# A change to a kernel

A Trainium2 kernel in raw Bass. Each change is traced through the code before it is run; then its result is given, and at the end why.

## The inputs

The reference program's inputs, by name, type and shape:

~~~text
x: float32 [8, 100, 512]
ctx_2048: float32 [8, 361, 512]
mask_BxSxS2_ff0: float32 [8, 100, 361]
L0_xattn_decay: float32 []
L0_xattn_W_in: float32 [512, 512]
L0_xattn_b_in: float32 [512]
L0_xattn_W_out: float32 [512, 512]
L0_xattn_b_out: float32 [512]
L0_xattn_gamma: float32 [512]
L0_xattn_beta: float32 [512]
L0_ffn_w1: float32 [2048, 512]
L0_ffn_w2: float32 [512, 2048]
L0_ffn_gamma: float32 [512]
L1_xattn_wq: float32 [512, 512]
L1_xattn_bq: float32 [512]
L1_xattn_wk: float32 [512, 512]
L1_xattn_bk: float32 [512]
L1_xattn_wv: float32 [512, 512]
L1_xattn_bv: float32 [512]
L1_xattn_wo: float32 [512, 512]
L1_xattn_bo: float32 [512]
L1_ffn_gate_w: float32 [8, 512]
L1_ffn_gate_b: float32 [8]
L1_ffn_bias: float32 [8]
L1_ffn_w1: float32 [8, 352, 512]
L1_ffn_b1: float32 [8, 352]
L1_ffn_w2: float32 [8, 512, 352]
L1_ffn_b2: float32 [8, 512]
~~~

## The kernel

This version passes the check below. Parts that the changes do not touch are left out, as marked.

~~~python
from contextlib import ExitStack
import concourse.bass as bass
from concourse import mybir
ALU = mybir.AluOpType
ACT = mybir.ActivationFunctionType
AX = mybir.AxisListType
F32 = mybir.dt.float32
F32R = mybir.dt.float32r
BF16 = mybir.dt.bfloat16
FP8 = mybir.dt.float8e4
I32 = mybir.dt.int32
B, S, D = 8, 100, 512
T = 361
P = 128
KC = D // P
NT = 3
TC = -(-T // NT)
TP = 364
HEADS, HD = 16, 32
HPC = P // HD
VW = HEADS * HD
FF = 2048
FC = FF // P
NW = 4
WP = D * FF // P // NW
E, EH = 8, 352
EC = 118
EHP = 3 * EC
TOPK = 2
NBLK = (B * S * TOPK + E * (P - 1)) // P
ZW = D + E + 8
C_TOK = D + E
LN_EPS, RMS_EPS = 1e-5, 1e-6
MAGIC = 1.5 * 2.0 ** 23
QMAX = 127.0
def block_kernel(nc, x, ctxT, mask, decay, win, b_in, wout, b_out, gamma0, beta0, w1, w2, gammaf,
                 wq, bq, wk, bk, wv, bv, wo, bo, gate_w, gate_b, gate_bias, ew1, eb1, ew2, out):
    with ExitStack() as whole:
        def sb(stack, name, shape, dt=F32):
            return stack.enter_context(nc.sbuf_tensor(name, shape, dt))
        sems = {}
        def sem(name):
            if name not in sems:
                sems[name] = whole.enter_context(nc.semaphore(name))
            return sems[name]
        credited = ("g1", "g2", "gelu", "hq0", "hq1", "hqT0", "k_copied", "oQT", "oQb",
                    "o_norm", "o_back", "oT_out", "summ_used", "t1", "t2", "v_copied", "v_mm", "x1", "x2", "x3",
                    *(f"{name}{r}" for name in ("p_copied", "p_turned") for r in range(2)),
                    *(f"{name}{r}" for name in ("exp", "masked", "score") for r in range(HPC)))
        def after(count):
            return count + 1
        summ_dram = nc.dram_tensor("summary_rows", [B, D], F32, kind="Internal").ap()
        slots_in = nc.dram_tensor("slots_in", [NBLK * P, ZW], F32, kind="Internal").ap()
        sums_out = nc.dram_tensor("sums_out", [B * S + P, D], F32, kind="Internal").ap()
        swo_dram = nc.dram_tensor("wo_scales", [D], F32, kind="Internal").ap()
        CT = sb(whole, "CT", [P, B, KC * TP])
        VS = sb(whole, "VS", [P, B * NT * VW])
        XR = sb(whole, "XR", [P, B, D])
# ... lines 59 to 61 left out
        before = sb(whole, "before", [P, P])
        zeros = sb(whole, "zeros", [P, ZW // 2])
        cols = sb(whole, "cols", [P, 48])
        ps = whole.enter_context(nc.psum_tensor("ps", [P, 8, 512], F32))
        def vs(b):
            return VS[:, bass.ds(b * (NT * VW), NT * VW)]
        a = ExitStack()
        wkH, wkL = sb(a, "wkH", [P, KC, D], F32R), sb(a, "wkL", [P, KC, D], F32R)
# ... lines 70 to 91 left out
        asum = sb(a, "asum", [P, 2, NW])
        wsc = sb(a, "wsc", [P, 2, 4])
        cw, krow = h[:, 0:TP], h[:, TP:2 * TP]
        junk = [h[:, (2 + i) * TP:(2 + i) * TP + T] for i in range(3)]
        summ, boutB = xq[0:B, :], y[0:B, :]
        a.close()
        def stage(i):
            at = 2 * NT * VW + (i % NW) * WP
            return VS[:, at:at + WP]
        bb = ExitStack()
        staging = ExitStack()
        wst = sb(staging, "wst", [P, 2, KC, D])
        wstb = sb(staging, "wstb", [P, 2, KC, D], BF16)
        qn = sb(bb, "qn", [P, 2, KC, S])
        maskS = sb(bb, "maskS", [P, 2, T + 1])
        sN = sb(bb, "sN", [P, HPC, TP])
        pE = sb(bb, "pE", [P, HPC, NT * TC + 1])
        pT = sb(bb, "pT", [P, 2 * KC, NT, S])
        sums, oTs = sb(bb, "sums", [P, 2, HEADS]), sb(bb, "oTs", [P, KC, S])
        nmx = sb(bb, "nmx", [P, HEADS])
        oN = sb(bb, "oN", [P, D])
        oQb = sb(bb, "oQb", [P, D], BF16)
        oQT = sb(bb, "oQT", [P, KC, S], BF16)
        g2 = sb(bb, "g2", [P, D])
        xq2b = sb(bb, "xq2b", [P, D], BF16)
        xq2T = oQT
        xbo = sb(bb, "xbo", [P, D])
        y2 = sb(bb, "y2", [P, D])
        sxB = sb(bb, "sxB", [P, S])
        t1 = sb(bb, "qt", [P, KC, S])
        swqB, bqB = sb(bb, "swqB", [P, KC, S]), sb(bb, "bqB", [P, KC, S])
        bvB, boB, swoB = sb(bb, "bvB", [P, D]), sb(bb, "boB", [P, D]), sb(bb, "swoB", [P, D])
        wqT = sb(bb, "wqT", [P, 2, KC, D], BF16)
        wsm = sb(bb, "wsm", [P, 4, 2, KC])
        bqS = sb(bb, "bqS", [P, KC])
        st6b, mvb = sb(bb, "st6b", [P, 6]), sb(bb, "mvb", [P, 2])
        tb = sb(bb, "tb", [P, 24])
        rinv = sb(bb, "rinv", [P, HEADS])
        bb.close()
        staging.close()
        cc = ExitStack()
        z, zT = sb(cc, "z", [P, B, ZW]), sb(cc, "zT", [P, 2, KC, S])
        st6c, mvc = sb(cc, "st6c", [P, B, 6]), sb(cc, "mvc", [P, B, 2])
        rsc = sb(cc, "rsc", [P, 2, B])
        gwT, gbB = sb(cc, "gwT", [P, KC, E]), sb(cc, "gbB", [P, 2, E])
        sc, sc2, cand = (sb(cc, n_, [P, B, E]) for n_ in ("sc", "sc2", "cand"))
        hot = sb(cc, "hot", [P, 3, B, E])
        best = sb(cc, "best", [P, 2, B])
        first_ = sb(cc, "first", [P, 2, B])
        iot = sb(cc, "iot", [P, B, E])
        gate = sb(cc, "gate", [P, 4, B])
# ... lines 143 to 154 left out
        C_MAGIC, C_NMAGIC, C_HALF, C_DEC, C_K, C_SUM = 0, 1, 2, 3, 4, 5
        C_EXP = 6
        def batches(eng, body):
            body(0, 0, 0, True, False)
            with eng.Fori(0, B // 2 - 1) as it:
                body(it * 2 + 1, 1, it, False, False)
                body(it * 2 + 2, 0, it + 1, False, False)
            body(B - 1, 1, B // 2 - 1, False, True)
        def passes(eng, body):
            with eng.Fori(0, B - 1) as b:
                body(b, False)
            body(B - 1, True)
        def blocks(body):
            for s in range(NBLK + 1):
                body(s, s % 2, s // 2)
        def started(s):
            return s > 0
        def within(s, ahead):
            return s + ahead < NBLK
        def block_expert(engine, s):
            return nc.values_load(blk_x[0:1, bass.ds(s, 1)], engines=[engine], min_val=0, max_val=E - 1,
                                  skip_runtime_bounds_check_because="it is a count held to E - 1 when made")
        def chain(eng, name, per):
            class Chain:
                def turn(self, t):
                    self.base, self.k = t * per, 0
                def __call__(self, ins, by_itself=False):
                    self.k += 1
                    ins.then_inc(sem(name), 1)
                    if by_itself:
                        alone(eng, (name, self.base + self.k))
                    else:
                        eng.wait_ge(sem(name), self.base + self.k)
                def end(self):
                    assert self.k == per, (name, self.k)
            return Chain()
        TURN = 2
        def groups_mixed(groups):
            return groups + 2
        def behind(b, i, first):
            if i >= 0:
                return b, i
            return None if first else (b - 1, i + HEADS)
        def read_by_heads(eng, b):
            for r in range(HPC):
                eng.wait_ge(sem(f"score{r}"), after((b + 1) * KC))
        def alone(eng, *waits):
            for name, v in waits:
                eng.wait_ge(sem(name), v)
            eng.sem_inc(sem("gone_on"), 1)
        block = whole.enter_context(nc.Block())
        @block.sync
        def _(sp):
            sp.dma_start(cols[:, C_DEC:C_DEC + 1], decay.partition_broadcast(P)).then_inc(sem("biases_in"), 16)
            sp.dma_start(biases[:, 0, :], b_in).then_inc(sem("biases_in"), 16)
            sp.dma_start(biases[:, 1, :], bk).then_inc(sem("biases_in"), 16)
            sp.dma_start(CT[:, 0, :], ctxT[0]).then_inc(sem("ctx_in0"), 16)
            sp.dma_start(stage(0), wk).then_inc(sem("stage_in0"), 16)
            sp.dma_start(stage(1), wv).then_inc(sem("stage_in1"), 16)
            for c in range(2):
                sp.dma_start(stage(2 + c), w1[c]).then_inc(sem(f"stage_in{2 + c}"), 16)
            for b in range(1, B):
                sp.dma_start(CT[:, b, :], ctxT[b]).then_inc(sem(f"ctx_in{b}"), 16)
# ... lines 218 to 223 left out
            sp.dma_start(XR[0:S], x).then_inc(sem("vec_in"), 16)
            for t, src in ((gamma0B, gamma0), (beta0B, beta0), (gammafB, gammaf)):
                sp.dma_start(t[0:S, :], src.partition_broadcast(S)).then_inc(sem("vec_in"), 16)
            for c in range(NW):
                sp.wait_ge(sem("ternary"), c + 1)
                sp.dma_start(stage(2 + c), w2[c]).then_inc(sem(f"stage_in{(2 + c) % NW}"), 16)
            sp.wait_ge(sem("consts"), 1)
            for i in range(NBLK // 4):
                sp.dma_start(slots_in[i * 4 * P:(i + 1) * 4 * P].rearrange("(p r) (q c) -> p (r q) c", r=4, q=2),
                             zeros[:].unsqueeze(1).to_broadcast([P, 8, ZW // 2])).then_inc(sem("slots_zero"), 16)
            sp.wait_ge(sem("summ_ready"), 1)
            sp.dma_start(summ_dram, summ).then_inc(sem("scratch_out"), 16)
# ... lines 236 to 242 left out
            sp.dma_start(bqS[:], bq).then_inc(sem("wqo_in"), 16)
            for t, src in ((bvB, bv), (boB, bo)):
                sp.dma_start(t[0:S, :], src.partition_broadcast(S)).then_inc(sem("bvo_in"), 16)
            sp.wait_ge(sem("wscale"), 1)
            sp.dma_start(swo_dram.rearrange("(j p) -> p j", p=P), wsm[:, 1, 1, :], allow_slow_non_contiguous=True)\
# ... lines 248 to 252 left out
            def expert_loads(b, j, more):
                read_by_heads(sp, b)
                sp.dma_start(CT[:, b, 0:KC * EH], ew1[b]).then_inc(sem("experts_in"), 16)
                sp.wait_ge(sem("mixed"), groups_mixed((b + 1) * KC))
                sp.dma_start(vs(b)[0:EC, 0:3 * D], ew2[b]).then_inc(sem("experts_in"), 16)
                if more:
                    sp.wait_ge(sem("mask_used"), b + 1)
                    sp.dma_start(maskS[0:S, j, 0:T], mask[b + 2]).then_inc(sem(f"mask_in{j}"), 16)
# ... lines 261 to 272 left out
            def load_block(s):
                sp.dma_start(xin[:, s % 2], slots_in[s * P:(s + 1) * P]).then_inc(sem(f"x_in{s % 2}"), 16)
# ... lines 275 to 284 left out
        def _(g):
            n = [0]
            def step(ins):
                n[0] += 1
                ins.then_inc(sem("pool_setup"), 1)
                g.wait_ge(sem("pool_setup"), n[0])
# ... lines 291 to 299 left out
            g.wait_ge(sem("consts"), 1)
            def rsqrt(dst, src, tmp, eps, tag, count, width=1):
                g.tensor_scalar(tmp, src, eps, None, ALU.add).then_inc(sem(tag + "_t"), 1)
                g.wait_ge(sem(tag + "_t"), count)
                half = cols[0:S, C_HALF:C_HALF + 1]
                half = half if width == 1 else half.to_broadcast([S, width])
                return g.tensor_tensor(dst, tmp, half, ALU.pow)
            g.wait_ge(sem("mv_all"), B)
            rsqrt(rs0[0:S, :], mv0[0:S, :, 1], rs0[0:S, :], LN_EPS, "rs_all", 1, B).then_inc(sem("rs_all"), 1)
            def norms(b):
# ... lines 310 to 321 left out
                g.tensor_tensor(tk[0:S, 7:8], tk[0:S, 3:4], tk[0:S, 6:7], ALU.mult).then_inc(sem("uscale"), 1)
            def body(b, last):
                alone(g, ("h_round", b + 1), ("t2", after(b * 2)))
                g.tensor_scalar(hq[0:S, FF // 2:], h[0:S, FF // 2:], -MAGIC, 1.0, ALU.add, ALU.mult)\
                 .then_inc(sem("hq1"), 1)
                if not last:
                    norms(b + 1)
            g.wait_ge(sem("vec_in"), 64)
# ... lines 330 to 334 left out
            for i in range(HPC):
                g.memset(pE[0:S, i, T:NT * TC + 1], 0.0).then_inc(sem("pool_setup"), 1)
            def rstd_b(b):
                alone(g, ("mvB", b + 1))
                rsqrt(tb[0:S, 1:2], mvb[0:S, 1:2], tb[0:S, 0:1], LN_EPS, "rsB_t", b + 1).then_inc(sem("rsB"), 1)
            def with_bo(b):
                g.wait_ge(sem("x3"), after(b))
                g.tensor_tensor(xbo[0:S], XR[0:S, b, :], boB[0:S], ALU.add).then_inc(sem("xbo"), 1)
            def body(b, j, u, first, last):
                if not first:
                    with_bo(b - 1)
                if not last:
                    rstd_b(b + 1)
            rstd_b(0)
# ... lines 349 to 383 left out
        def _(act):
# ... lines 385 to 387 left out
            act.wait_ge(sem("stage_in0"), 16)
            act.copy(wkH[:].rearrange("p k n -> p (k n)"), stage(0)).then_inc(sem("wkvH"), 1)
            act.wait_ge(sem("stage_in1"), 16)
            act.copy(wvH[:].rearrange("p k n -> p (k n)"), stage(1)).then_inc(sem("wkvH"), 1)
            act.wait_ge(sem("consts"), 1)
            def high_context(b):
                act.copy(cxH[:].rearrange("p k t -> p (k t)"), CT[:, b, :]).then_inc(sem("cxH"), 1)
            for w in range(2):
                for c in range(NW):
# ... lines 397 to 407 left out
                for c in range(NW):
                    act.activation(stage(2 + c), stage(2 + c), ACT.Identity, bias=cols[:, C_MAGIC:C_MAGIC + 1],
                                   scale=wsc[:, w, 2:3]).then_inc(sem("w_round"), 1)
            def body(b, last):
                for m in range(KC):
                    if m == KC - 1:
                        act.wait_ge(sem("t1"), after(b + 1))
                        act.copy(xqT[:].rearrange("p k s -> p (k s)"), ps[:, 6, 0:KC * S // 2].bitcast(BF16))\
                           .then_inc(sem("xqT"), 1)
                    alone(act, ("k_mm", b * KC + m + 1))
# ... lines 418 to 422 left out
                for m in range(4):
                    act.wait_ge(sem("g1"), after(b * 4 + m + 1))
                    act.activation(h[0:S, m * 512:(m + 1) * 512], ps[0:S, 2 + m, :], ACT.Gelu,
                                   scale=tk[0:S, 12:13]).then_inc(sem("gelu"), 1)
                for half in range(2):
                    act.wait_ge(sem("t2"), after(b * 2 + 1 + half))
                    act.copy(hqT[:, half * 8:half * 8 + 8, :].rearrange("p k s -> p (k s)"),
                             ps[:, 6 + half, 0:4 * S].bitcast(BF16)).then_inc(sem("hqT0"), 1)
                if not last:
                    alone(act, ("v_mm", after((b + 1) * NT)))
                    high_context(b + 1)
            passes(act, body)
            act.wait_ge(sem("hqT0"), after(2 * B))
            act.copy(cols[:, 21:22], cols[:, 0:1]).then_inc(sem("a_done"), 1)
            act.wait_ge(sem("a_done"), 4)
            act.wait_ge(sem("wscale"), 2)
            for w in range(2):
                for j in range(KC):
                    act.activation(wst[:, w, j, :], wst[:, w, j, :], ACT.Identity, bias=cols[:, C_MAGIC:C_MAGIC + 1],
                                   scale=wsm[:, 2, w, j:j + 1]).then_inc(sem("wq_round"), 1)
            for i in range(0, 8, 2):
                act.wait_ge(sem("wq_t"), i + 1)
                act.copy(wqT[:, i // KC, i % KC, :], ps[:, i, 0:D // 2].bitcast(BF16)).then_inc(sem("wqT_act"), 1)
            def turned_x(b):
                act.wait_ge(sem("xq2_t"), b + 1)
                act.copy(xq2T[:].rearrange("p k s -> p (k s)"), ps[:, 7, 0:KC * S // 2].bitcast(BF16))\
                   .then_inc(sem("xq2T"), 1)
            def turned_o(b):
                act.wait_ge(sem("oq_t"), b + 1)
                act.copy(oQT[:].rearrange("p k s -> p (k s)"), ps[:, 7, 0:KC * S // 2].bitcast(BF16))\
                   .then_inc(sem("oQT"), 1)
            def copy_turned(bt, ht):
                r, n = ht % 2, bt * 8 + ht // 2
                act.wait_ge(sem(f"p_turned{r}"), after(n + 1))
                act.wait_ge(sem("mixed"), groups_mixed(bt * KC + ht // HPC - 1))
                act.copy(pT[0:TC, ht % (2 * HPC)].rearrange("p c s -> p (c s)"), ps[0:TC, 4 + r, 0:NT * S])\
                   .then_inc(sem(f"p_copied{r}"), 1)
            def body(b, j, u, first, last):
                for h_ in range(HEADS):
                    g, q = h_ // HPC, h_ % HPC
                    act.wait_ge(sem(f"masked{q}"), after(b * KC + g + 1))
                    if not (first and g == 0):
                        act.wait_ge(sem(f"p_turned{h_ % 2}"), after(b * 8 + h_ // 2 - 1))
                    act.activation(pE[0:S, q, 0:T], sN[0:S, q, 0:T], ACT.Exp, scale=-1.0, bias=nmx[0:S, h_:h_ + 1],
                                   accum_out=sums[0:S, j, h_:h_ + 1]).then_inc(sem(f"exp{q}"), 1)
                    at_turn = behind(b, h_ - TURN, first)
                    if at_turn:
                        copy_turned(*at_turn)
                    if h_ == 1 and not last:
                        turned_x(b + 1)
                    if h_ == 3 and not first:
                        rows_out(b - 1)
                    if h_ == 11 and not first:
                        turned_o(b - 1)
            def rows_out(b):
                act.wait_ge(sem("mixed"), groups_mixed((b + 1) * KC))
                act.wait_ge(sem("o_back"), after(b))
                act.copy(oTs[:].rearrange("p k s -> p (k s)"), ps[:, 6, 0:KC * S]).then_inc(sem("oT_out"), 1)
            act.wait_ge(sem("wq_t"), 8)
            turned_x(0)
            batches(act, body)
            for ht in range(HEADS - TURN, HEADS):
                copy_turned(B - 1, ht)
            rows_out(B - 1)
            turned_o(B - 1)
            act.wait_ge(sem("oQT"), after(B))
            act.copy(cols[:, 21:22], cols[:, 1:2]).then_inc(sem("b_done"), 1)
            act.wait_ge(sem("b_done"), 4)
            for b in range(B):
                act.wait_ge(sem("z_t"), b + 1)
                act.copy(zT[:, b % 2].rearrange("p k s -> p (k s)"), ps[:, b % 2, 0:KC * S]).then_inc(sem("zT"), 1)
            act.wait_ge(sem("gap"), 1)
            act.activation(gate[0:S, 1], gate[0:S, 0], ACT.Exp).then_inc(sem("gap_exp"), 1)
            def step(s, j, u):
                if started(s):
                    act.wait_ge(sem("h_turned"), s)
                    act.copy(hTe[0:EC, 1 - j].rearrange("p c s -> p (c s)"), ps[0:EC, 5 - j, 0:3 * P])\
                       .then_inc(sem("hT"), 1)
                if within(s, 0):
                    act.wait_ge(sem("h_biased"), s + 1)
                    act.activation(hs[:, j, 0:EH], hb[:, j], ACT.Silu).then_inc(sem("h_act"), 1)
                if started(s):
                    act.wait_ge(sem("y_mm"), s)
                    if s > 2:
                        act.wait_ge(sem(f"y_out{1 - j}"), 16 * ((s - 1) // 2))
                    act.wait_ge(sem("x_taken"), s)
                    act.activation(yb[:, 1 - j], ps[:, 7 - j, :], ACT.Copy, scale=share[:, s - 1:s])\
                       .then_inc(sem("y_copied"), 1)
# ... lines 511 to 513 left out
        def _(pe):
            for name in credited:
                pe.sem_inc(sem(name), 1)
            pe.sem_inc(sem("mixed"), 2)
            pe.wait_ge(sem("consts"), 1)
            def weight_total(w):
                pe.wait_ge(sem("abs_sum"), NW * (w + 1))
                pe.matmul(ps[:, 5, w * NW:(w + 1) * NW], ones[:, :], asum[:, w, :], start=True, stop=True)\
                  .then_inc(sem("pe_once"), 1)
# ... lines 523 to 537 left out
            def keys(b, m):
                if m < 2:
                    pe.wait_ge(sem("v_copied"), after(b * NT))
                else:
                    pe.wait_ge(sem("k_copied"), after(b * KC + m - 1))
                n = 0
                for wt, cx in ((wkH, cxH), (wkL, cxH), (wkH, cxL)):
                    for k in range(KC):
                        mm = pe.matmul(ps[:, m % 2, 0:TP], wt[:, k, m * P:(m + 1) * P], cx[:, k, :],
                                       start=(n == 0), stop=(n == 3 * KC - 1))
                        n += 1
                mm.then_inc(sem("k_mm"), 1)
            def values(b, c):
                if c < 2:
                    pe.wait_ge(sem("k_copied"), after(b * KC + c + 3))
                else:
                    pe.wait_ge(sem("v_copied"), after(b * NT + 1))
                n = 0
                for cx, wt in ((cxH, wvH), (cxH, wvL), (cxL, wvH)):
                    for k in range(KC):
                        mm = pe.matmul(ps[0:TC, c % 2, :], cx[:, k, c * TC:(c + 1) * TC], wt[:, k, :],
                                       start=(n == 0), stop=(n == 3 * KC - 1))
                        n += 1
                mm.then_inc(sem("v_mm"), 1)
            def body(b, last):
                pe.wait_ge(sem("cxL"), b + 1)
                for m in range(KC - 1):
# ... lines 565 to 567 left out
                for k in range(KC):
                    mm = pe.transpose(ps[:, 6, k * S // 2:(k + 1) * S // 2].bitcast(BF16), xqb[0:S, k * P:(k + 1) * P],
                                      identb[0:S, 0:S])
                mm.then_inc(sem("t1"), 1)
                keys(b, KC - 1)
                alone(pe, ("xqT", b + 1), ("ternary", NW), ("gelu", after(b * 4)))
# ... lines 574 to 582 left out
                pe.wait_ge(sem("x2"), after(b))
                for half in range(2):
                    for k in range(8):
                        mm = pe.transpose(ps[:, 6 + half, k * S // 2:(k + 1) * S // 2].bitcast(BF16),
                                          hq[0:S, (half * 8 + k) * P:(half * 8 + k + 1) * P], identb[0:S, 0:S])
                    mm.then_inc(sem("t2"), 1)
                values(b, 2)
                alone(pe, ("hqT0", after(b * 2 + 2)), ("ternary", 2 * NW))
                for k in range(FC):
                    mm = pe.matmul(ps[0:S, 7, :], hqT[:, k, :], w2q[:, k * D:(k + 1) * D],
                                   start=(k == 0), stop=(k == FC - 1))
                mm.then_inc(sem("g2"), 1)
            passes(pe, body)
            pe.wait_ge(sem("x2"), after(B))
            pe.matmul(ps[:, 0, 0:1], ones[:, :], ones[:, 0:1], start=True, stop=True).then_inc(sem("a_done"), 1)
            pe.wait_ge(sem("a_done"), 4)
            for i in range(8):
                w, k = divmod(i, KC)
                pe.wait_ge(sem("wq_b"), (w + 1) * KC)
                for j in range(KC):
                    mm = pe.transpose(ps[:, i, j * P // 2:(j + 1) * P // 2].bitcast(BF16),
                                      wstb[:, w, j, k * P:(k + 1) * P], identb[:, :])
                mm.then_inc(sem("wq_t"), 1)
            pe.wait_ge(sem("wqT_act"), 4)
            pe.wait_ge(sem("wqT_dve"), 4)
            def turn_rows(src, name, b):
                for k in range(KC):
                    mm = pe.transpose(ps[:, 7, k * S // 2:(k + 1) * S // 2].bitcast(BF16), src[0:S, k * P:(k + 1) * P],
                                      identb[0:S, 0:S])
                mm.then_inc(sem(name), 1)
            def queries(b):
                pe.wait_ge(sem("xq2T"), b + 1)
                pe.transpose(ps[:, 7, KC * S:(KC + 1) * S], tb[0:S, 4:5].to_broadcast([S, P]), ident[0:S, 0:S])
                for m in range(KC):
                    for k in range(KC):
                        mm = pe.matmul(ps[:, 7, m * S:(m + 1) * S], wqT[:, 0, k, m * P:(m + 1) * P], xq2T[:, k, :],
                                       start=(k == 0), stop=(k == KC - 1))
                mm.then_inc(sem("q_mm"), 1)
            def out_rows(b):
                pe.wait_ge(sem("oQT"), after(b + 1))
                for k in range(KC):
                    mm = pe.matmul(ps[0:S, 7, :], oQT[:, k, :], wqT[:, 1, k, :], start=(k == 0), stop=(k == KC - 1))
                mm.then_inc(sem("wo_mm"), 1)
            def scores(b, g):
                if g == 0:
                    pe.wait_ge(sem("q_ready"), b + 1)
                for r in range(HPC):
                    pe.wait_ge(sem(f"masked{r}"), after(b * KC + g))
                for r in range(HPC):
                    at = slice(r * HD, (r + 1) * HD)
                    pe.matmul(ps[0:S, r, 0:T], qn[at, b % 2, g, :], CT[at, b, g * TP:g * TP + T], start=True, stop=True)\
                      .then_inc(sem(f"score{r}"), 1)
            def turn_head(b, h_):
                r, n = h_ % 2, b * 8 + h_ // 2
                pe.wait_ge(sem(f"exp{h_ % HPC}"), after(b * KC + h_ // HPC + 1))
                pe.wait_ge(sem(f"p_copied{r}"), after(n))
                for c in range(NT):
                    mm = pe.transpose(ps[0:TC, 4 + r, c * S:(c + 1) * S], pE[0:S, h_ % HPC, c * TC:(c + 1) * TC],
                                      ident[0:S, 0:S])
                mm.then_inc(sem(f"p_turned{r}"), 1)
            def mix_group(b, g):
                for r in range(2):
                    pe.wait_ge(sem(f"p_copied{r}"), after(b * 8 + 2 * g + 2))
                if g == 0:
                    pe.wait_ge(sem("oT_out"), after(b))
                for c in range(NT):
                    for r in range(HPC):
                        at = c * VW + (g * HPC + r) * HD
                        mm = pe.matmul(ps[r * HD:(r + 1) * HD, 6, g * S:(g + 1) * S], vs(b)[0:TC, at:at + HD],
                                       pT[0:TC, (g * HPC + r) % (2 * HPC), c, :], start=(c == 0), stop=(c == NT - 1))
                mm.then_inc(sem("mixed"), 1)
            def rows_back(b):
                pe.wait_ge(sem("oT_out"), after(b + 1))
                if b < B - 2:
                    pe.wait_ge(sem("q_ready"), b + 3)
                pe.wait_ge(sem("x3"), after(b))
                for k in range(KC):
                    mm = pe.transpose(ps[0:S, 7, k * P:(k + 1) * P], oTs[:, k, :], ident[:, :])
                mm.then_inc(sem("o_back"), 1)
            def body(b):
                for h_ in range(HEADS):
                    g = h_ // HPC
                    if h_ % HPC == 0:
                        if g < KC - 1:
                            scores(b, g + 1)
                        elif b < B - 1:
                            scores(b + 1, 0)
                    turn_head(b, h_)
                    if h_ % HPC == 1 and b * KC + g:
                        mix_group(*divmod(b * KC + g - 1, KC))
                    if h_ == 0 and b < B - 1:
                        pe.wait_ge(sem("xq2b"), b + 2)
                        pe.wait_ge(sem("x3"), after(b - 1))
                        turn_rows(xq2b, "xq2_t", b + 1)
                    if h_ == 2 and b < B - 1:
                        queries(b + 1)
                    if h_ == 4 and b:
                        rows_back(b - 1)
                    if h_ == 9 and b:
                        pe.wait_ge(sem("oQb"), after(b))
                        turn_rows(oQb, "oq_t", b - 1)
                    if h_ == 11 and b:
                        out_rows(b - 1)
            pe.wait_ge(sem("xq2b"), 1)
            turn_rows(xq2b, "xq2_t", 0)
            queries(0)
            scores(0, 0)
            for b in range(B):
                body(b)
            mix_group(B - 1, KC - 1)
            rows_back(B - 1)
            pe.wait_ge(sem("oQb"), after(B))
            turn_rows(oQb, "oq_t", B - 1)
            out_rows(B - 1)
            pe.wait_ge(sem("x3"), after(B))
            pe.matmul(ps[:, 0, 0:1], ones[:, :], ones[:, 0:1], start=True, stop=True).then_inc(sem("b_done"), 1)
            pe.wait_ge(sem("b_done"), 4)
            pe.wait_ge(sem("experts_in"), 32 * E)
            pe.wait_ge(sem("c_in"), 64)
            for b in range(B + 1):
                if b < B:
                    pe.wait_ge(sem("z"), b + 1)
                    for k in range(KC):
                        mm = pe.transpose(ps[:, b % 2, k * S:(k + 1) * S], z[0:S, b, k * P:(k + 1) * P],
                                          ident[0:S, 0:S])
                    mm.then_inc(sem("z_t"), 1)
                if b:
                    pe.wait_ge(sem("zT"), b)
                    for k in range(KC):
                        mm = pe.matmul(ps[0:S, 2, (b - 1) * E:b * E], zT[:, (b - 1) % 2, k, :], gwT[:, k, :],
                                       start=(k == 0), stop=(k == KC - 1))
                    mm.then_inc(sem("logit"), 1)
            pe.wait_ge(sem("hot"), 1)
            both = hot[0:S, 2].rearrange("p b e -> p (b e)")
            pe.matmul(ps[0:S, 3, 0:B * E], before[0:S, 0:S], both, start=True, stop=False)
            for d in range(1, B):
                pe.matmul(ps[0:S, 3, d * E:B * E], ones[0:S, 0:S], both[:, 0:(B - d) * E],
                          start=False, stop=(d == B - 1))
# ... lines 721 to 723 left out
            def turn_x(s, j, u):
                pe.wait_ge(sem(f"x_in{j}"), u * 16 + 16)
                for k in range(KC):
                    mm = pe.transpose(ps[:, j, k * P:(k + 1) * P], xin[:, j, k * P:(k + 1) * P], ident[:, :])
                mm.then_inc(sem("x_turned"), 1)
            def step(s, j, u):
                if within(s, 0):
                    e = block_expert(mybir.EngineType.PE, s)
                    pe.wait_ge(sem("xT"), s + 1)
                    for k in range(KC):
                        mm = pe.matmul(ps[:, 2 + j, 0:EH], xT[:, j, k, :], CT[:, e, k * EH:(k + 1) * EH],
                                       start=(k == 0), stop=(k == KC - 1))
                    mm.then_inc(sem("h_mm"), 1)
                if started(s):
                    pe.wait_ge(sem("h_act"), s)
                    for c in range(3):
                        mm = pe.transpose(ps[0:EC, 5 - j, c * P:(c + 1) * P], hs[:, 1 - j, c * EC:(c + 1) * EC], ident[:, :])
                    mm.then_inc(sem("h_turned"), 1)
                if within(s, 1):
                    turn_x(s + 1, 1 - j, u + j)
                if started(s):
                    e = block_expert(mybir.EngineType.PE, s - 1)
                    pe.wait_ge(sem("hT"), s)
                    for c in range(3):
                        mm = pe.matmul(ps[:, 7 - j, :], hTe[0:EC, 1 - j, c, :], vs(e)[0:EC, c * D:(c + 1) * D],
                                       start=(c == 0), stop=(c == 2))
                    mm.then_inc(sem("y_mm"), 1)
# ... lines 751 to 754 left out
        def _(dve):
            ch = once = chain(dve, "dve_once", 0)
            ch.turn(0)
            ch(dve.memset(krow, 1.0))
# ... lines 759 to 782 left out
            def w_scale(w):
                dve.wait_ge(sem("pe_once"), 2 * w + 2)
                ch(dve.tensor_reduce(wsc[:, w, 0:1], ps[:, 5, w * NW:(w + 1) * NW], AX.X, ALU.add))
                ch(dve.tensor_scalar(wsc[:, w, 1:2], wsc[:, w, 0:1], 1.0 / (D * FF), 1e-5, ALU.mult, ALU.max))
                dve.reciprocal(wsc[:, w, 2:3], wsc[:, w, 1:2]).then_inc(sem("w_scale"), 1)
            def ternary(w):
                dst = (w1q, w2q)[w]
                for c in range(NW):
                    dve.wait_ge(sem("w_round"), NW * w + c + 1)
                    ch(dve.tensor_scalar(stage(2 + c), stage(2 + c), MAGIC - 1.0, MAGIC + 1.0, ALU.max, ALU.min))
                    dve.tensor_scalar(dst[:, c * WP:(c + 1) * WP], stage(2 + c), MAGIC, None, ALU.subtract,
                                      saturate=False).then_inc(sem("ternary"), 1)
            dve.wait_ge(sem("pe_once"), 1)
            dve.tensor_tensor(xm[:], ps[:, 7, 0:KC * B].rearrange("p (k b) -> p k b", k=KC),
                              biases[:, 2, :].unsqueeze(2).to_broadcast([P, KC, B]), ALU.add).then_inc(sem("xm"), 1)
            w_scale(0)
            ternary(0)
# ... lines 800 to 806 left out
            def low_context(b):
                dve.wait_ge(sem("cxH"), b + 1)
                dve.tensor_tensor(cxL[:].rearrange("p k t -> p (k t)"), CT[:, b, :],
                                  cxH[:].rearrange("p k t -> p (k t)").bitcast(F32), ALU.subtract)\
                   .then_inc(sem("cxL"), 1)
# ... lines 812 to 815 left out
            dve.wait_ge(sem("rs_all"), 1)
            chr_, ch = chain(dve, "dve_rows", 8), chain(dve, "dve_a", 7)
            def rows(b):
                chr_.turn(b)
# ... lines 820 to 833 left out
            def ffn_rows(b):
# ... lines 835 to 848 left out
                chr_(dve.tensor_scalar(xq[0:S], y[0:S], tk[0:S, 11:12], MAGIC, ALU.mult, ALU.add))
                dve.wait_ge(sem("t1"), after(b))
                dve.tensor_scalar(xqb[0:S], xq[0:S], MAGIC, None, ALU.subtract).then_inc(sem("xqb"), 1)
                chr_.end()
            def body(b, last):
                ch.turn(b)
                xr = XR[0:S, b, :]
# ... lines 856 to 871 left out
                dve.tensor_scalar(hq[0:S, 0:FF // 2], h[0:S, 0:FF // 2], MAGIC, None, ALU.subtract)\
                   .then_inc(sem("hq0"), 1)
                for c in range(NT):
                    if c == NT - 1 and not last:
                        rows(b + 1)
                    dve.wait_ge(sem("v_mm"), after(b * NT + c + 1))
                    dve.tensor_copy(vs(b)[0:TC, c * VW:(c + 1) * VW], ps[0:TC, c % 2, :]).then_inc(sem("v_copied"), 1)
                if not last:
                    low_context(b + 1)
                ch(dve.tensor_scalar(tk[0:S, 22:23], tk[0:S, 19:20], wsc[0:S, 1, 1:2], 1.0 / QMAX, ALU.mult, ALU.mult))
                if not last:
                    ffn_rows(b + 1)
                dve.wait_ge(sem("g2"), after(b + 1))
# ... lines 885 to 891 left out
            dve.tensor_copy(cols[:, 22:23], cols[:, 0:1]).then_inc(sem("a_done"), 1)
            dve.wait_ge(sem("a_done"), 4)
            ch = once
            dve.wait_ge(sem("wqo_in"), 48)
            for w in range(2):
                for j in range(KC):
                    ins = dve.tensor_reduce(wsm[:, 0, w, j:j + 1], wst[:, w, j, :], AX.X, ALU.max,
                                            apply_absolute_value=True)
            ch(ins)
            dve.tensor_scalar(wsm[:, 1], wsm[:, 0], 1.0 / QMAX, 1e-8, ALU.mult, ALU.max).then_inc(sem("wscale"), 1)
            dve.wait_ge(sem("wscale"), 1)
            dve.reciprocal(wsm[:, 2], wsm[:, 1]).then_inc(sem("wscale"), 1)
            dve.wait_ge(sem("wqo_in"), 48)
            inv = float(HD) ** -0.5
            for m in range(KC):
                dve.tensor_scalar(swqB[:, m, :], ones[:, 0:S], wsm[:, 1, 0, m:m + 1], inv, ALU.mult, ALU.mult)
                ch(dve.tensor_scalar(bqB[:, m, :], ones[:, 0:S], bqS[:, m:m + 1], inv, ALU.mult, ALU.mult))
            for i in range(8):
                dve.wait_ge(sem("wq_round"), i + 1)
                dve.tensor_scalar(wstb[:, i // KC, i % KC, :], wst[:, i // KC, i % KC, :], MAGIC, None, ALU.subtract)\
                   .then_inc(sem("wq_b"), 1)
            for i in range(1, 8, 2):
                dve.wait_ge(sem("wq_t"), i + 1)
                dve.tensor_copy(wqT[:, i // KC, i % KC, :], ps[:, i, 0:D // 2].bitcast(BF16)).then_inc(sem("wqT_dve"), 1)
            dve.wait_ge(sem("bvo_in"), 48)
            chp, chf = chain(dve, "dve_prep", 9), chain(dve, "dve_finish", 7)
            def row_scale(ch, rows, am, scale, inv_):
                ch(dve.tensor_reduce(am, rows, AX.X, ALU.max, apply_absolute_value=True))
                ch(dve.tensor_scalar(scale, am, 1.0 / QMAX, 1e-8, ALU.mult, ALU.max))
                ch(dve.reciprocal(inv_, scale))
            def prep_stats(b, j):
                chp.turn(b)
                chp(dve.bn_stats(st6b[0:S], XR[0:S, b, :]), True)
                dve.bn_aggr(mvb[0:S], st6b[0:S]).then_inc(sem("mvB"), 1)
            def prep_norm(b, j):
                dve.wait_ge(sem("rsB"), b + 1)
                chp(dve.tensor_scalar(g2[0:S], XR[0:S, b, :], mvb[0:S, 0:1], tb[0:S, 1:2], ALU.subtract, ALU.mult))
            def prep_scale(b, j):
                row_scale(chp, g2[0:S], tb[0:S, 3:4], tb[0:S, 4:5], tb[0:S, 5:6])
            def prep_round(b, j):
                chp(dve.tensor_scalar(g2[0:S], g2[0:S], tb[0:S, 5:6], MAGIC, ALU.mult, ALU.add))
                dve.tensor_scalar(xq2b[0:S], g2[0:S], MAGIC, None, ALU.subtract).then_inc(sem("xq2b"), 1)
            def prep_rescale(b, j):
                dve.wait_ge(sem("q_mm"), b + 1)
                chp(dve.tensor_copy(sxB[:], ps[:, 7, KC * S:(KC + 1) * S]))
                chp(dve.tensor_tensor(t1[:], ps[:, 7, 0:KC * S].rearrange("p (k s) -> p k s", k=KC),
                                      sxB[:].unsqueeze(1).to_broadcast([P, KC, S]), ALU.mult))
            def prep_bias(b, j):
                chp(dve.tensor_tensor(t1[:], t1[:], swqB[:], ALU.mult))
                dve.tensor_tensor(qn[:, j], t1[:], bqB[:], ALU.add).then_inc(sem("q_ready"), 1)
                chp.end()
            def finish1(b, j):
                chf.turn(b)
                dve.wait_ge(sem("o_back"), after(b + 1))
                chf(dve.reciprocal(rinv[0:S], sums[0:S, j]))
                dve.tensor_tensor(oN[0:S].rearrange("p (h w) -> p h w", h=HEADS),
                                  ps[0:S, 7, :].rearrange("p (h w) -> p h w", h=HEADS),
                                  rinv[0:S].unsqueeze(2).to_broadcast([S, HEADS, HD]), ALU.mult).then_inc(sem("o_norm"), 1)
            def finish2(b, j):
                dve.wait_ge(sem("o_norm"), after(b + 1))
                chf(dve.tensor_tensor(oN[0:S], oN[0:S], bvB[0:S], ALU.add))
            def finish3(b, j):
                row_scale(chf, oN[0:S], tb[0:S, 6:7], tb[0:S, 7:8], tb[0:S, 8:9])
            def finish4(b, j):
                chf(dve.tensor_scalar(oN[0:S], oN[0:S], tb[0:S, 8:9], MAGIC, ALU.mult, ALU.add))
                dve.tensor_scalar(oQb[0:S], oN[0:S], MAGIC, None, ALU.subtract).then_inc(sem("oQb"), 1)
            def finish5(b, j):
                dve.wait_ge(sem("wo_mm"), b + 1)
                chf(dve.scalar_tensor_tensor(out=y2[0:S], in0=ps[0:S, 7, :], scalar=tb[0:S, 7:8], in1=swoB[0:S],
                                             op0=ALU.mult, op1=ALU.mult))
                chf.end()
                dve.wait_ge(sem("xbo"), b + 1)
                dve.tensor_tensor(XR[0:S, b, :], y2[0:S], xbo[0:S], ALU.add).then_inc(sem("x3"), 1)
            def body(b, j, u, first, last):
                dve.wait_ge(sem(f"mask_in{j}"), 16 * u + 16)
                for h_ in range(HEADS):
                    q, n = h_ % HPC, b * KC + h_ // HPC
                    alone(dve, (f"score{q}", after(n + 1)), (f"exp{q}", after(n)))
                    dve.tensor_tensor_reduce(out=sN[0:S, q, 0:T], in0=ps[0:S, q, 0:T], in1=maskS[0:S, j, 0:T],
                                             scale=-1.0, scalar=3.4e38, op0=ALU.add, op1=ALU.min,
                                             accum_out=nmx[0:S, h_:h_ + 1]).then_inc(sem(f"masked{q}"), 1)
                    if not first and h_ in finish_at:
                        finish_at[h_](b - 1, 1 - j)
                    if not last and h_ in prep_at:
                        prep_at[h_](b + 1, 1 - j)
                dve.tensor_copy(cols[:, 24:25], cols[:, 0:1]).then_inc(sem("mask_used"), 1)
            finish_at = {9: finish1, 10: finish2, 11: finish3, 12: finish4, 15: finish5}
            prep_at = {0: prep_stats, 1: prep_norm, 2: prep_scale, 3: prep_round, 6: prep_rescale, 7: prep_bias}
            for step in prep_at.values():
                step(0, 0)
            batches(dve, body)
            for step in finish_at.values():
                step(B - 1, (B - 1) % 2)
            dve.wait_ge(sem("x3"), after(B))
            dve.tensor_copy(cols[:, 22:23], cols[:, 1:2]).then_inc(sem("b_done"), 1)
            dve.wait_ge(sem("b_done"), 4)
            dve.wait_ge(sem("c_in"), 64)
            dve.wait_ge(sem("c_setup"), 8)
            ch = once
            for b in range(B):
                ch(dve.bn_stats(st6c[0:S, b, :], XR[0:S, b, :]))
                dve.bn_aggr(mvc[0:S, b, :], st6c[0:S, b, :]).then_inc(sem("mv_all"), 1)
            dve.wait_ge(sem("rs_all"), 2)
            for b in range(B):
                dve.tensor_scalar(z[0:S, b, 0:D], XR[0:S, b, :], mvc[0:S, b, 0:1], rsc[0:S, 1, b:b + 1],
                                  ALU.subtract, ALU.mult).then_inc(sem("z"), 1)
            dve.wait_ge(sem("logit"), B)
            def over_b(v):
                return v.unsqueeze(1).to_broadcast([S, B, E])
            def over_e(v):
                return v.unsqueeze(2).to_broadcast([S, B, E])
            ch(dve.tensor_tensor(sc2[0:S], ps[0:S, 2, 0:B * E].rearrange("p (b e) -> p b e", b=B),
                                 over_b(gbB[0:S, 0]), ALU.add))
# ... lines 1005 to 1039 left out
            dve.tensor_copy(slotI[0:S], slot[0:S]).then_inc(sem("slots"), 1)
            ch(dve.tensor_tensor(blk_e[:], blk_no[:], need[0:1, 3].unsqueeze(1).to_broadcast([1, NBLK, E]), ALU.is_ge))
            ch(dve.tensor_reduce(blk_f[:, 0], blk_e[:], AX.X, ALU.add))
            ch(dve.tensor_scalar(blk_f[:, 1], blk_f[:, 0], float(E - 1), None, ALU.min))
            dve.tensor_copy(blk_x[:], blk_f[:, 1]).then_inc(sem("block_experts"), 1)
            dve.wait_ge(sem("block_experts"), 1)
            def copy_x(s, j):
                dve.wait_ge(sem("x_turned"), s + 1)
                dve.tensor_copy(xT[:, j].rearrange("p k s -> p (k s)"), ps[:, j, :]).then_inc(sem("xT"), 1)
            def take_x(s, j, e):
                dve.tensor_copy(share[:, s:s + 1], xin[:, j, bass.ds(D + e, 1)])
                ch(dve.tensor_scalar(vacant[:, s:s + 1], xin[:, j, C_TOK:C_TOK + 1], 0.0, part[:], ALU.is_equal, ALU.mult))
                dve.tensor_scalar(backI[:, s:s + 1], xin[:, j, C_TOK:C_TOK + 1], vacant[:, s:s + 1], -1.0, ALU.add, ALU.add)\
                   .then_inc(sem("x_taken"), 1)
            def step(s, j, u):
                if within(s, 0):
                    e = block_expert(mybir.EngineType.DVE, s)
                    take_x(s, j, e)
                    alone(dve, ("h_mm", s + 1))
                    dve.tensor_tensor(hb[:, j], ps[:, 2 + j, 0:EH], b1B[:, e, :], ALU.add).then_inc(sem("h_biased"), 1)
                if within(s, 1):
                    copy_x(s + 1, 1 - j)
            copy_x(0, 0)
            blocks(step)
def kernel(**inputs):
# ... lines 1065 to 1068 left out
    def chunked(w):
        return w.reshape(-1, P, w.shape[-1]).transpose(1, 0, 2)
    def column(v):
        return v.reshape(-1, P).T
    def pieces(w):
        return w.reshape(P, NW, -1).transpose(1, 0, 2)
# ... lines 1075 to 1108 left out
    for name, v in laid:
        arrays[f"in_{name}"] = np.ascontiguousarray(v)
        args.append(nc.dram_tensor(f"in_{name}", v.shape, F32, kind="ExternalInput").ap())
    args.append(nc.dram_tensor("out_0", (B, S, D), F32, kind="ExternalOutput").ap())
# ... lines 1113 to 1116 left out
~~~

## The check

Each version is built for the chip and then run in the instruction-level simulator with its race detector on. The run must end, and the outputs must be finite and agree with the reference within bounds. A version can fail by a data race, a semaphore race, a deadlock, NaN or inf, wrong values, a read of memory that it has not written, or a refusal by the build. The simulator fills memory that was never written with NaN and refuses most reads of bytes that still belong to an earlier tile.

## Change 1, to the kernel above

~~~diff
--- before.py
+++ after.py
@@ -114,7 +114,7 @@
         oQT = sb(bb, "oQT", [P, KC, S], BF16)
         g2 = sb(bb, "g2", [P, D])
         xq2b = sb(bb, "xq2b", [P, D], BF16)
-        xq2T = oQT
+        xq2T = sb(bb, "xq2T", [P, KC, S], BF16)
         xbo = sb(bb, "xbo", [P, D])
         y2 = sb(bb, "y2", [P, D])
         sxB = sb(bb, "sxB", [P, S])
@@ -468,9 +468,9 @@
                     at_turn = behind(b, h_ - TURN, first)
                     if at_turn:
                         copy_turned(*at_turn)
-                    if h_ == 1 and not last:
+                    if h_ == 6 and not last:
                         turned_x(b + 1)
-                    if h_ == 3 and not first:
+                    if h_ == 2 and not first:
                         rows_out(b - 1)
                     if h_ == 11 and not first:
                         turned_o(b - 1)
@@ -653,8 +653,6 @@
                 mm.then_inc(sem("mixed"), 1)
             def rows_back(b):
                 pe.wait_ge(sem("oT_out"), after(b + 1))
-                if b < B - 2:
-                    pe.wait_ge(sem("q_ready"), b + 3)
                 pe.wait_ge(sem("x3"), after(b))
                 for k in range(KC):
                     mm = pe.transpose(ps[0:S, 7, k * P:(k + 1) * P], oTs[:, k, :], ident[:, :])
@@ -670,16 +668,18 @@
                     turn_head(b, h_)
                     if h_ % HPC == 1 and b * KC + g:
                         mix_group(*divmod(b * KC + g - 1, KC))
-                    if h_ == 0 and b < B - 1:
+                    if h_ == 2 and b:
+                        rows_back(b - 1)
+                    if h_ == 5 and b < B - 1:
                         pe.wait_ge(sem("xq2b"), b + 2)
-                        pe.wait_ge(sem("x3"), after(b - 1))
+                        pe.wait_ge(sem("o_norm"), after(b))
                         turn_rows(xq2b, "xq2_t", b + 1)
-                    if h_ == 2 and b < B - 1:
+                    if h_ == 7 and b < B - 1:
                         queries(b + 1)
-                    if h_ == 4 and b:
-                        rows_back(b - 1)
-                    if h_ == 9 and b:
+                    if h_ == 10 and b:
                         pe.wait_ge(sem("oQb"), after(b))
+                        if b < B - 1:
+                            pe.wait_ge(sem("q_taken"), b + 2)
                         turn_rows(oQb, "oq_t", b - 1)
                     if h_ == 11 and b:
                         out_rows(b - 1)
@@ -914,7 +914,7 @@
                 dve.wait_ge(sem("wq_t"), i + 1)
                 dve.tensor_copy(wqT[:, i // KC, i % KC, :], ps[:, i, 0:D // 2].bitcast(BF16)).then_inc(sem("wqT_dve"), 1)
             dve.wait_ge(sem("bvo_in"), 48)
-            chp, chf = chain(dve, "dve_prep", 9), chain(dve, "dve_finish", 7)
+            chp, chf = chain(dve, "dve_prep", 8), chain(dve, "dve_finish", 7)
             def row_scale(ch, rows, am, scale, inv_):
                 ch(dve.tensor_reduce(am, rows, AX.X, ALU.max, apply_absolute_value=True))
                 ch(dve.tensor_scalar(scale, am, 1.0 / QMAX, 1e-8, ALU.mult, ALU.max))
@@ -934,9 +934,10 @@
             def prep_rescale(b, j):
                 dve.wait_ge(sem("q_mm"), b + 1)
                 chp(dve.tensor_copy(sxB[:], ps[:, 7, KC * S:(KC + 1) * S]))
-                chp(dve.tensor_tensor(t1[:], ps[:, 7, 0:KC * S].rearrange("p (k s) -> p k s", k=KC),
-                                      sxB[:].unsqueeze(1).to_broadcast([P, KC, S]), ALU.mult))
+                dve.tensor_tensor(t1[:], ps[:, 7, 0:KC * S].rearrange("p (k s) -> p k s", k=KC),
+                                  sxB[:].unsqueeze(1).to_broadcast([P, KC, S]), ALU.mult).then_inc(sem("q_taken"), 1)
             def prep_bias(b, j):
+                dve.wait_ge(sem("q_taken"), b + 1)
                 chp(dve.tensor_tensor(t1[:], t1[:], swqB[:], ALU.mult))
                 dve.tensor_tensor(qn[:, j], t1[:], bqB[:], ALU.add).then_inc(sem("q_ready"), 1)
                 chp.end()
@@ -975,8 +976,8 @@
                     if not last and h_ in prep_at:
                         prep_at[h_](b + 1, 1 - j)
                 dve.tensor_copy(cols[:, 24:25], cols[:, 0:1]).then_inc(sem("mask_used"), 1)
-            finish_at = {9: finish1, 10: finish2, 11: finish3, 12: finish4, 15: finish5}
-            prep_at = {0: prep_stats, 1: prep_norm, 2: prep_scale, 3: prep_round, 6: prep_rescale, 7: prep_bias}
+            finish_at = {7: finish1, 8: finish2, 9: finish3, 10: finish4, 15: finish5}
+            prep_at = {0: prep_stats, 2: prep_norm, 4: prep_scale, 5: prep_round, 12: prep_rescale, 13: prep_bias}
             for step in prep_at.values():
                 step(0, 0)
             batches(dve, body)
~~~

### Trace

**Step 1. Hunks, in order.**
- `xq2T` stops being an alias of `oQT` and gets its own [128, 4, 100] BF16 buffer.
- ACT body: `turned_x(b + 1)` moves from head 1 to 6, and `rows_out(b - 1)` from 3 to 2.
- PE `rows_back`: the `q_ready` wait (`b + 3` for `b < B - 2`) is removed.
- PE body: `rows_back(b - 1)` moves from 4 to 2. The xq2b turn moves from 0 to 5 and waits on `o_norm` instead of `x3`. `queries` moves from 2 to 7. The oQb turn moves from 9 to 10 with a new wait on `q_taken`.
- Chain `dve_prep` goes from 9 to 8; the first product into `t1` increments `q_taken`, and `prep_bias` waits on it.
- Finish steps move to 7, 8, 9, 10, 15; prep steps to 0, 2, 4, 5, 12, 13. PSUM bank 7 is the contested resource.

**Step 2. Space and names.** The printed phase-b tensors add up to about 84.6 KB per partition, and CT, VS and XR to 112,128 B. The new buffer adds 800 B, for a printed total near 200 KB against roughly 208 KiB usable. Lines 59 to 61 are left out, but there are over 10 KB of slack. `xq2T` is written by `turned_x` before `queries` reads it, because of `pe.wait_ge(sem("xq2T"), b + 1)`. Tensors after it shift by 800 B. The left-out phase-boundary loads are not visible, so nothing is claimed about them; the printed engine crossings wait for `a_done` and `b_done` to reach 4.

**Step 3. Chain count.** `prep_stats` 1, `prep_norm` 1, `row_scale` 3, `prep_round` 1, the `sxB` copy 1 and the first multiply in `prep_bias` 1 give 8, so `assert self.k == per` holds. The product into `t1` has left the chain. Is its reader ordered? `dve.wait_ge(sem("q_taken"), b + 1)` stands directly before the multiply that reads `t1`. For b = 0 the count is 1, with no credit, and it is met only by the product. The `sxB` copy is still waited for through the chain.

**Step 4. Bank 7 on the first trip.** Before the loop, `queries(0)` writes bank 7 and `prep_rescale(0)` reads it. `scores(0, 0)` waits for `q_ready` 1, which follows that read. In body 0, head 5 waits for `o_norm` after(0) = 1, which is the credit. The xq2b turn then follows a bank that is free. ACT copies at its head 6, PE waits for `xq2T` 2 at head 7, `queries(1)` writes, and DVE reads at head 12. No oQb turn occurs at b = 0.

Next comes `rows_back(0)` in body 1, head 2, with the `q_ready` wait gone. Its `x3` after(0) = 1 is only the credit. What orders it behind DVE's read of `queries(1)`? PE issued `scores(1, 0)` at head 12 of body 0, behind `pe.wait_ge(sem("q_ready"), b + 1)` = 2, and `q_ready` 2 comes after `q_taken` 2. The removed wait is replaced by that one.

**Step 5. Bank 7 on a middle trip, b = 3.**
- Head 2, `rows_back(2)`: `x3` after(2) = 3 means `finish5(1)` has finished, so the bank holding `out_rows(1)` has been read. `q_ready` 4 was already seen.
- Head 5: `o_norm` after(3) = 4 is the credit plus `finish1` of 0, 1 and 2, so the read of `rows_back(2)` is complete.
- Head 7: `xq2T` 5 means ACT's copy has finished.
- Head 10: `q_taken` 5 means `prep_rescale(4)` has read both the scale rows and the queries.
- Head 11: `oQT` after(3) = 4 means `turned_o(2)` has read the bank. `finish5(2)` then reads, and the next `rows_back` waits for its `x3`.
Every change of owner has a wait. The PSUM page of the Trainium skill requires guarding by bank and quadrant, and each of these waits is for a completed reader.

**Step 6. Last trip, b = 7.** Heads 5 and 7 are skipped. Head 10 has no `q_taken` wait, but there was no `queries(8)`. The preceding reader of bank 7 is `finish1(6)`, and `oQb` after(7) comes after `finish2`'s wait on `o_norm`. In the epilogue, `rows_back(7)` waits for `x3` after(7) = 8, then `oQb` 9 and `oQT` 9.

**Step 7. Can the new waits form a cycle?** Take body b.
- PE head 2 needs `rows_out(b - 1)`, which needs `mixed` 4b + 2. The last group of b - 1 is issued at PE head 1 and needs heads 14 and 15 copied, which ACT does at its heads 0 and 1. ACT head 2 also copies head 0, turned at PE head 0. This closes.
- PE head 4, `scores(b, 2)`, needs mask 7. Mask 7 needs `scores(b, 1)` from PE head 0 and exp 3. DVE's prep at 5 waits for nothing from PE.
- PE head 5 waits for `finish1(b - 1)` at DVE head 7. That needs `o_back` from PE head 2 and mask 7 as above, and does not need ACT head 6. `mix_group(b, 0)` needs head 3 copied, at ACT head 5. Is ACT stuck at 6? It waits only for PE head 5.
- PE head 8 needs mask 11, hence exp 7. ACT reaches 7 after `turned_x`, already supplied by head 5.
- PE head 10 waits for DVE head 12. Mask 12 needs `scores(b, 3)` from PE head 8 and exp 8; `q_mm` comes from PE head 7. Exp 8 needs turned head 4, and ACT's copies before it reach head 5.
- PE head 11 needs `turned_o` at ACT 11, which needs `oq_t` from PE head 10 and, before it, head 9's copy; its `mixed` wait 4b + 3 is met by head 5.
- PE head 12 needs `q_ready` from DVE 13 and mask 15. Mask 15 needs exp 11, issued before `turned_o`, and `finish5` stands after mask 15.
No edge turns back. GpSimd's `with_bo(b - 1)` needs only `finish5(b - 2)`, so `rsB` arrives for `prep_norm` at head 2.

**Step 8. Buffers reused under the new order.** `xq2b` and `tb[0:S, 4:5]` are rewritten at DVE 5 and 4 of the next body, after DVE saw `q_mm` of the preceding queries. `oQb` is rewritten at 10 after `wo_mm`. `oTs` is rewritten after `o_back` after(b - 1). `xq2T` is rewritten after `xq2_t`, attached to a PE transpose behind the earlier queries; the TensorE page says MATMULs end in program order. `oQT` follows the same pattern through `oq_t`. `sums` of b - 1 are complete, since PE waited for each exp before the mix that leads to `o_back`.

**Step 9. Semaphores.** `o_norm` has a credit from PE and otherwise increments from DVE alone. PE's wait for 1 at b = 0 can be met only by the credit, because `finish1(0)` needs PE's later `o_back`. `q_taken` has one incrementer, and its next increment needs later PE work. One more semaphore name is added; the total cannot be formed from the printed lines, but nothing printed suggests that the semaphores run out.

**Step 10. Weighing.** No fault was found. The riskiest new access is `rows_back(b - 1)` writing bank 7 at head 2 without its `q_ready` wait, closed by the `q_ready` wait in `scores(b, 0)`. The remaining doubt is in left-out phase-boundary lines. The forecast is that the version passes.

Verdict before the run: it passes the check (chance of passing: 90 in 100).

### Result

The version passed the check. It also gave the right result on a Trainium2 chip.

## Why change 1 passed

A near version failed with a data race:

~~~text
PsumBankConflict: PSUM bank conflict (core 0): Activation READ(ps) and the earlier PE WRITE(ps) both use PSUM bank 4, partitions 0-31, and nothing orders them: the earlier instruction is PE instruction #1195 and engine Activation is only synchronized with PE instructions through #1191.
Prior Instruction I-2057 :  PE Matmult out=[dt.bfloat16@ps_set+4996:[[8192, 128], [1, 100]]] in=[dt.bfloat16@identb_set:[[128, 100], [1, 100]], dt.bfloat16@xq2b_set+384:[[512, 100], [1, 128]]] start_tensor_calc=True stop_tensor_calc=True is_transpose=True tile_size=(128, 128) tile_position=(0, 0)  update:S[xq2_t]++1
[cut]
~~~

From that version to this one (the hunks that bear on the fault; 2 others are left out):

~~~diff
--- before.py
+++ after.py
@@ -190,6 +190,4 @@
             return Chain()
         TURN = 2
-        X_TURN, O_TURN = 4, 5
-        turned_at = slice(NT * S, NT * S + KC * S // 2)
         def groups_mixed(groups):
             return groups + 2
@@ -448,9 +446,9 @@
             def turned_x(b):
                 act.wait_ge(sem("xq2_t"), b + 1)
-                act.copy(xq2T[:].rearrange("p k s -> p (k s)"), ps[:, X_TURN, turned_at].bitcast(BF16))\
+                act.copy(xq2T[:].rearrange("p k s -> p (k s)"), ps[:, 7, 0:KC * S // 2].bitcast(BF16))\
                    .then_inc(sem("xq2T"), 1)
             def turned_o(b):
                 act.wait_ge(sem("oq_t"), b + 1)
-                act.copy(oQT[:].rearrange("p k s -> p (k s)"), ps[:, O_TURN, turned_at].bitcast(BF16))\
+                act.copy(oQT[:].rearrange("p k s -> p (k s)"), ps[:, 7, 0:KC * S // 2].bitcast(BF16))\
                    .then_inc(sem("oQT"), 1)
             def copy_turned(bt, ht):
@@ -608,8 +606,7 @@
             pe.wait_ge(sem("wqT_act"), 4)
             pe.wait_ge(sem("wqT_dve"), 4)
-            def turn_rows(src, name, bank):
+            def turn_rows(src, name, b):
                 for k in range(KC):
-                    at = NT * S + k * S // 2
-                    mm = pe.transpose(ps[:, bank, at:at + S // 2].bitcast(BF16), src[0:S, k * P:(k + 1) * P],
+                    mm = pe.transpose(ps[:, 7, k * S // 2:(k + 1) * S // 2].bitcast(BF16), src[0:S, k * P:(k + 1) * P],
                                       identb[0:S, 0:S])
                 mm.then_inc(sem(name), 1)
@@ -672,21 +669,21 @@
                     if h_ % HPC == 1 and b * KC + g:
                         mix_group(*divmod(b * KC + g - 1, KC))
-                    if h_ == 3 and b:
+                    if h_ == 2 and b:
                         rows_back(b - 1)
-                    if h_ == 4 and b < B - 1:
+                    if h_ == 5 and b < B - 1:
                         pe.wait_ge(sem("xq2b"), b + 2)
-                        turn_rows(xq2b, "xq2_t", X_TURN)
+                        pe.wait_ge(sem("o_norm"), after(b))
+                        turn_rows(xq2b, "xq2_t", b + 1)
                     if h_ == 7 and b < B - 1:
-                        pe.wait_ge(sem("o_norm"), after(b))
                         queries(b + 1)
-                    if h_ == 9 and b:
+                    if h_ == 10 and b:
                         pe.wait_ge(sem("oQb"), after(b))
-                        turn_rows(oQb, "oq_t", O_TURN)
-                    if h_ == 11 and b:
                         if b < B - 1:
                             pe.wait_ge(sem("q_taken"), b + 2)
+                        turn_rows(oQb, "oq_t", b - 1)
+                    if h_ == 11 and b:
                         out_rows(b - 1)
             pe.wait_ge(sem("xq2b"), 1)
-            turn_rows(xq2b, "xq2_t", X_TURN)
+            turn_rows(xq2b, "xq2_t", 0)
             queries(0)
             scores(0, 0)
~~~

The easiest place to break was the sharing of bank 7. It now carries, per body, `rows_back`, the xq2b turn, `queries`, the oQb turn and `out_rows`, in an order different from before. Each takeover follows a wait for the last reader:
- `x3` and the `q_ready` wait in `scores` before `rows_back`
- `pe.wait_ge(sem("o_norm"), after(b))` before the xq2b turn
- `xq2T` before `queries`
- `oQb` and `q_taken` before the oQb turn
- `oQT` before `out_rows`

The near version put the turns in spare columns of banks 4 and 5, from column `NT * S`. `turn_head` and `copy_turned` use those banks for heads. The printed PE write, `xq2b_set+384` with `update:S[xq2_t]`, is the last of four transposes into bank 4. ACT was synchronized only through #1191, just before those four. The reader is likely `copy_turned`, which waits for `p_turned0` and `mixed`, not for `xq2_t`. Disjoint columns do not help. The deciding rule, stated in the message and on the PSUM page of the Trainium skill, is that two engines in one bank and quadrant must be ordered. With `ps[:, 7, ...]` in `turn_rows`, `turned_x` and `turned_o`, no turn shares a bank with a head's copy. The bank 5 counterpart was not reported. This version also ran correctly on a chip.

The trace in hindsight. The forecast was right. Steps 4 to 6 decided it, following bank 7 through the first, a middle and the last trip; step 7 ruled out a cycle by hand. The recounts hold: 8 links in `dve_prep`, `x3` 3, `o_norm` 4, `q_taken` 5 and `oQT` 4 at b = 3, and 84,624 B of printed phase-b tensors before the added 800 B. Step 2 left lines 59 to 61 and the phase-boundary loads open, and step 9 could not total the semaphores. The build and the run settle both for this version. The trace did not ask why the turns sit outside banks 4 and 5, which is what the near version shows.

To carry over. When PE writes to a shared PSUM bank are moved or reordered, list every reader of that bank on other engines, whatever columns it reads. For each change of owner, find the wait that covers the last reader and, in the other direction, the last PE write.
